# A change to a kernel

A Trainium2 kernel in raw Bass. Each change is traced through the code before it is run; then its result is given, and at the end why.

## The inputs

From the reference program:

~~~python
kernel_name = 'mk_gnn_ffn_d1_gnn_r8_b2bea6'
~~~

The reference program's inputs, by name, type and shape:

~~~text
x: float32 [1250, 512]
src: int32 [20000]
dst: int32 [20000]
edge_attr_64: float32 [20000, 64]
L0_gnn_W1: float32 [1088, 512]
L0_gnn_b1: float32 [512]
L0_gnn_W2: float32 [512, 512]
L0_gnn_b2: float32 [512]
L0_gnn_W3: float32 [1024, 512]
L0_gnn_b3: float32 [512]
L0_gnn_W4: float32 [512, 512]
L0_gnn_b4: float32 [512]
L0_gnn_gamma: float32 [512]
L0_gnn_beta: float32 [512]
L0_ffn_gate_weight: float32 [16, 512]
L0_ffn_w1: float32 [16, 256, 512]
L0_ffn_w2: float32 [16, 512, 256]
~~~

## The kernel

This version passes the check below. Parts that the changes do not touch are left out, as marked.

~~~python
from contextlib import ExitStack
import concourse.bass as bass
from concourse import mybir
F32 = mybir.dt.float32
F32R = mybir.dt.float32r
I32 = mybir.dt.int32
ALU = mybir.AluOpType
ACT = mybir.ActivationFunctionType
AX_X = mybir.AxisListType.X
NODES, HID, EDGES, EDIM = 1250, 512, 20000, 64
EXPERTS, FFN = 16, 256
P = 128
NB = 125
NE = NB + 1
BLOCKS = NODES // NB
# ... lines 16 to 22 stand in the diff
X_MAX = 20.75
EXP_LN_SET = "natural_log_exp_and_others"
NO_NODE = 1 << 20
TOP_K = 2
ROW_PARTS = (slice(0, 112), slice(112, NB))
# ... lines 28 to 33 stand in the diff
    def inc(self, ins):
        self.n += 1
        ins.then_inc(self.sem, 1)
    def wait(self):
        self.eng.wait_ge(self.sem, self.n)
    def step(self, ins):
        self.inc(ins)
        self.wait()
def f32(ap):
    return ap.bitcast(F32)
def need(eng, sem, n):
    if not isinstance(n, int) or n > 0:
        eng.wait_ge(sem, n)
def item(i, c, slots=2, unroll=None):
# ... lines 48 to 51 left out
def steps(eng, step, first, last, lo, hi, unroll=2):
    for s in range(first, lo):
        step(0, s)
    with eng.Fori(0, (hi - lo + 1) // unroll) as i:
        for a in range(unroll):
            step(i, lo + a)
    for s in range(hi + 1, last + 1):
        step(0, s)
def gnn_ffn_kernel(nc, x, src, dst, edge_attr, W1, b1, W2, b2, W3, b3, W4, b4, gamma, beta, gate_w, w1, w2, out):
    top = ExitStack()
    with top:
        def dram(name, shape, dt):
# ... lines 64 to 71 stand in the diff
            return ctx.enter_context(nc.sbuf_tensor(name, shape, dt))
        ident = sb("ident", [P, P], F32)
        ones = sb("ones", [P, P], F32)
# ... lines 75 to 79 left out
        agg = sb("agg", [NB, BLOCKS, HID], F32)
        tri = sb("tri", [NB, NB], F32)
        lg = sb("lg", [NB, BLOCKS, 2 * EXPERTS], F32)
# ... lines 83 to 88 stand in the diff
        W2h = sb("W2h", [P, KC, HID], F32R, edge_ctx)
# ... lines 90 to 98 stand in the diff
        edge_ctx.close()
        x1_all = agg
# ... lines 101 to 103 left out
def prologue(nc, T):
    x, src, dst, edge_attr = T["x"], T["src"], T["dst"], T["edge_attr"]
    W1, W2 = T["W1"], T["W2"]
# ... lines 107 to 116 stand in the diff
            return ctx.enter_context(nc.sbuf_tensor(name, shape, dt))
        def pb(name, shape, dt=F32):
# ... lines 119 to 134 left out
        mv = sb("mv", [NB, BLOCKS, 2], F32)
        rs = sb("rs", [NB, 4, BLOCKS], F32)
# ... lines 137 to 164 stand in the diff
        ps_b = pb("ps_b", [P, 2, 512])
# ... lines 166 to 172 stand in the diff
        a_stored = [sem(f"a_stored{k}") for k in range(2)]
        b_stored = [sem(f"b_stored{k}") for k in range(2)]
# ... lines 175 to 180 stand in the diff
        def _(sp):
            x_rows = x.rearrange("(i p) d -> p i d", p=NB)
            for k in range(BLOCKS // 2):
                for rows in ROW_PARTS:
                    sp.dma_start(x_raw[rows, 2 * k:2 * k + 2, :], x_rows[rows, 2 * k:2 * k + 2, :]).then_inc(x_in[k], 16)
# ... lines 186 to 196 left out
            def step(i, c):
                t, k, _ = item(i, c - 1)
                if within(t, BLOCKS):
                    sp.wait_ge(S["a_out"], t + 1)
                    for rows in ROW_PARTS:
                        sp.dma_start(src_rows[bass.ds(t, 1), rows].rearrange("a p d -> (a p) d"), tabs[rows, k, 0, :]).then_inc(a_stored[k], 16)
                    sp.wait_ge(S["b_out"], t + 1)
                    for rows in ROW_PARTS:
                        sp.dma_start(dst_rows[bass.ds(t, 1), rows].rearrange("a p d -> (a p) d"), tabs[rows, k, 1, :]).then_inc(b_stored[k], 16)
# ... lines 206 to 210 left out
        def _(pool):
            nc.gpsimd.memset(next_i[:], NO_NODE).then_inc(S["next_set"], 1)
            c = Count(pool, S["pool_step"])
            c.inc(nc.gpsimd.memset(ident[:], 0.0))
            c.inc(nc.gpsimd.memset(ones[:], 1.0))
# ... lines 216 to 224 stand in the diff
            c.inc(nc.gpsimd.affine_select(out=tri[:], in_=tri[:], compare_op=ALU.is_gt, fill=0.0, base=0,
# ... lines 226 to 247 stand in the diff
                nc.gpsimd.memset(carrier[:], 0.0).then_inc(S["carried"], 1)
                with pool.If(unsorted > 0):
                    pool.wait_ge(S["pos_ready"], 1)
                    ea_cols = edge_attr.rearrange("(p j) d -> j p d", p=EP)
                    with pool.Fori(0, EJ) as j:
                        pool.dma_start(ea_row[:], ea_cols[bass.ds(j, 1)].rearrange("a p d -> (a p) d")).then_inc(S["scat_in"], 16)
                        nc.gpsimd.tensor_copy(rec_row[:], rec_i[:, bass.ds(j, 1), :].rearrange("p a r -> p (a r)")).then_inc(S["row_ready"], 1)
                        nc.gpsimd.tensor_copy(pos_row[:], pos_i[:, bass.ds(j, 1)]).then_inc(S["row_ready"], 1)
                        pool.wait_ge(S["row_ready"], j * 2 + 2)
                        pool.wait_ge(S["scat_in"], j * 16 + 16)
                        pool.wait_ge(S["carried"], j + 1)
                        nc.gpsimd.tensor_tensor(carrier[0:1, 0:1], carrier[0:1, 1:2], carrier[0:1, 1:2], ALU.add).then_inc(S["carried"], 1)
                        pool.indirect_dma_start(out=ea_scr[:, :], out_offset=bass.IndirectOffsetOnAxis(ap=pos_row[:, 0:1], axis=0),
# ... lines 261 to 270 stand in the diff
                    pool.wait_ge(S["xn_ready"], t + 1)
                    need(pool, S["xt_tr"], t - 1)
                    nc.gpsimd.tensor_copy(xn_op[0:NB, k, :], xn_all[:, bass.ds(t, 1), :].rearrange("p a d -> p (a d)")).then_inc(S["op_ready"], 1)
                if isinstance(i, int) and c == 3:
                    grouped()
# ... lines 276 to 279 left out
            nc.gpsimd.memset(agg[:], 0.0).then_inc(S["pool_step"], 1)
            c.n += 1
            unsorted = pool.value_load(flag_i[0:1, 0:1], min_val=0, max_val=EDGES)
# ... lines 283 to 290 stand in the diff
                act.dma_start(bias_raw[:, n, :], T[b].rearrange("(a n) -> a n", a=1).to_broadcast([2, HID])).then_inc(S["bias_in"], 16)
# ... lines 292 to 326 left out
        def _(dve):
# ... lines 328 to 353 left out
            def bias_rows(first, end, ready):
# ... lines 355 to 358 left out
                nc.vector.scalar_tensor_tensor(out=bias_r[0:2, first:end, :], in0=hi, scalar=row_is1[0:2, 0:1], in1=raw,
                                               op0=ALU.mult, op1=ALU.add).then_inc(S["bias_ready"], 1)
# ... lines 361 to 367 stand in the diff
                dve.wait_ge(S["next_in"], 32)
                c.step(nc.vector.tensor_tensor(below[:, BLOCKS + 1, :], next_i[:], dst_i[:], ALU.is_lt))
                nc.vector.tensor_reduce(out=row_cnt[:], in_=below[:], axis=AX_X, op=ALU.add).then_inc(S["cnt_ready"], 1)
            def first_edges():
                dve.wait_ge(S["cnt_sum"], 1)
# ... lines 373 to 403 stand in the diff
                    for b in range(BLOCKS + 1):
                        ins = nc.vector.tensor_tensor_scan(out=rank[:, b, :], data0=below[:, BLOCKS, :], data1=below[:, b, :],
                                                           initial=row_off[:, b:b + 1], op0=ALU.mult, op1=ALU.add)
                    ins.then_inc(S["rank_step"], 1)
                    dve.wait_ge(S["rank_step"], 1)
                    nc.vector.tensor_tensor(rank[:, 0:BLOCKS, :], rank[:, 1:BLOCKS + 1, :], rank[:, 0:BLOCKS, :], ALU.subtract).then_inc(S["rank_step"], 1)
                    nc.vector.tensor_tensor(below[:, 0:BLOCKS, :], below[:, 1:BLOCKS + 1, :], below[:, 0:BLOCKS, :], ALU.subtract).then_inc(S["rank_step"], 1)
# ... lines 411 to 415 left out
                    nc.vector.tensor_tensor(rank[:, 0:BLOCKS, :], rank[:, 0:BLOCKS, :], below[:, 0:BLOCKS, :], ALU.mult).then_inc(S["rank_step"], 1)
                    dve.wait_ge(S["rank_step"], 5)
                    nc.vector.tensor_reduce(out=pos_f[:], in_=rank[:, 0:BLOCKS, :].rearrange("p b j -> p j b"), axis=AX_X, op=ALU.add).then_inc(S["rank_step"], 1)
                    dve.wait_ge(S["rank_step"], 6)
                    nc.vector.tensor_copy(pos_i[:], pos_f[:]).then_inc(S["pos_ready"], 1)
            def step(i, c):
                t, k, _ = item(i, c)
                if within(t, BLOCKS):
                    dve.wait_ge(S["xT_hi"], t + 1)
                    nc.vector.tensor_tensor(xTl[:, k, :], ps_t[:, k, 0:KC * NE], f32(xTh[:, k, :]), ALU.subtract).then_inc(S["xT_lo"], 1)
                if isinstance(i, int) and c == 0:
                    bias_rows(0, 1, 1)
                    for w in range(KC, KC + KC // 2):
                        dve.wait_ge(S["w1_hi"], w + 1)
                        nc.vector.tensor_tensor(w1l[:, w, :], w1_raw[:, w, :], f32(w1h[:, w, :]), ALU.subtract).then_inc(S["w1_dst_lo"], 1)
                if isinstance(i, int) and c == 1:
# ... lines 432 to 440 stand in the diff
                    need(dve, b_stored[k], used * 32)
                    nc.vector.tensor_copy(tabs[:, k, 1, :], ps_b[0:NB, k, :]).then_inc(S["b_out"], 1)
                if isinstance(i, int) and c == 0:
# ... lines 444 to 454 stand in the diff
            def step(i, c):
# ... lines 456 to 463 left out
                if within(t, BLOCKS):
# ... lines 465 to 467 left out
                    for n, ps, ready, free in ((0, ps_a, "a_ready", "a_out"), (1, ps_b, "b_ready", "b_out")):
# ... lines 469 to 475 left out
                        for q in range(KC):
                            hi, lo = xTh[:, k, q * NE:(q + 1) * NE], xTl[:, k, q * NE:(q + 1) * NE]
# ... lines 478 to 481 left out
                if isinstance(i, int) and c == 2:
# ... lines 483 to 495 stand in the diff
    ctx, sems = ExitStack(), []
    with ctx:
        def sb(name, shape, dt=F32):
            return ctx.enter_context(nc.sbuf_tensor(name, shape, dt))
# ... lines 500 to 516 stand in the diff
        def slots(name, n):
# ... lines 518 to 537 stand in the diff
            for s in range(FIRST, LAST + 1):
                p = s + 5
                if exists(p):
                    k = p % IN
# ... lines 542 to 553 stand in the diff
        @block.gpsimd
        def _(pool):
            for s in range(FIRST, LAST + 1):
# ... lines 557 to 563 stand in the diff
                        pool.indirect_dma_start(out=gath[:, k, j, :], out_offset=None, in_=src_table[:, :],
                                                in_offset=bass.IndirectOffsetOnAxis(ap=idx_sl[:, p % IN, j, 0:1], axis=0)).then_inc(src_gath[k], 16)
                p = s + 1
                if exists(p):
                    k = p % GA
                    pool.wait_ge(*loaded(src_gath, GA, p, 32))
                    for j in range(2):
                        pool.indirect_dma_start(out=gath[:, k, j, :], out_offset=None, in_=dst_table[:, :],
                                                in_offset=bass.IndirectOffsetOnAxis(ap=idx_sl[:, p % IN, j, 1:2], axis=0),
                                                compute_op=ALU.add).then_inc(both_gath[k], 16)
# ... lines 574 to 583 stand in the diff
        def _(act):
            nc.scalar.preload_act_table_set(EXP_LN_SET)
            for s in range(FIRST, LAST + 1):
# ... lines 587 to 618 left out
                if exists(g):
                    act.wait_ge(S["ln2"], g + 1)
# ... lines 621 to 626 stand in the diff
            def add_sums(p, j):
                b = dve.value_load(block_i[0:1, p * 2 + j:p * 2 + j + 1], min_val=0, max_val=BLOCKS - 1)
                row = agg[:, bass.ds(b, 1), :].rearrange("p a d -> p (a d)")
                dve.wait_ge(S["sum_ps"], p + 1)
                if p * 2 + j > 0:
# ... lines 632 to 662 stand in the diff
                        dve.wait_ge(S["lin2_ps"], r - 1)
                    nc.vector.tensor_copy(hTh[:, r % 2], h).then_inc(S["h_hi"], 1)
                if exists(f):
                    dve.wait_ge(S["quot2"], f + 1)
                    nc.vector.scalar_tensor_tensor(out=a3, in0=a3, scalar=1.0, in1=ps_2[:, f % 2],
                                                   op0=ALU.subtract, op1=ALU.mult).then_inc(S["msg_ready"], 1)
# ... lines 669 to 675 stand in the diff
                    nc.vector.tensor_tensor(hTl[:, r % 2], h, f32(hTh[:, r % 2]), ALU.subtract).then_inc(S["h_lo"], 1)
                if exists(g):
# ... lines 678 to 688 stand in the diff
        def _(pe):
# ... lines 690 to 706 left out
            for s in range(FIRST, LAST + 1):
# ... lines 708 to 713 stand in the diff
                    gathered_bank(p, 0)
                    if p >= 5:
                        pe.wait_ge(S["summed"], (p - 4) * 2)
                    gathered_bank(p, 1).then_inc(S["gath_read"], 1)
# ... lines 718 to 720 left out
                if exists(p):
                    for d in range(KC):
                        nc.tensor.matmul(ps_1[:, p % 2, d, :], Wch[:, d * P:(d + 1) * P], eaT[:, p % 2, :], start=False, stop=False, skip_group_check=True)
                        ins = nc.tensor.matmul(ps_1[:, p % 2, d, :], Wcl[:, d * P:(d + 1) * P], eaT[:, p % 2, :], start=False, stop=True, skip_group_check=True)
# ... lines 725 to 739 stand in the diff
                        pe.wait_ge(S["msg_ready"], r - 1)
# ... lines 741 to 747 stand in the diff
                        pe.wait_ge(S["summed"], (n - 5) * 2 + 1)
                    for j in range(2):
                        ins = nc.tensor.transpose(ps_1[:, n % 2, 0, j * P:(j + 1) * P], ea_sl[:, n % IN, j, :], ident[:])
                    ins.then_inc(S["eaT_ps"], 1)
# ... lines 752 to 754 left out
def node_phase(nc, T):
    ident, minus_r, plus_r, bias_r = T["ident"], T["minus_r"], T["plus_r"], T["bias_r"]
    half_col, eps_col, agg, xn_all = T["half_col"], T["eps_col"], T["agg"], T["xn_all"]
    w_raw, w3h, w3l = T["w_raw"], T["w3h"], T["w3l"]
# ... lines 759 to 762 left out
    with ctx:
        def sb(name, shape, dt=F32):
            return ctx.enter_context(nc.sbuf_tensor(name, shape, dt))
# ... lines 766 to 796 left out
        S = {n: sem(n) for n in names}
# ... lines 798 to 802 left out
        FIRST, LAST, LO, HI = -1, BLOCKS + 4, 5, BLOCKS - 2
# ... lines 804 to 811 left out
            def step(i, c):
                z, kz, _ = item(i, c - 3)
                if within(z, BLOCKS):
                    sp.wait_ge(S["xl_ready"], z + 1)
                    for rows in ROW_PARTS:
                        sp.dma_start(xl_rows[bass.ds(z, 1), rows].rearrange("a p d -> (a p) d"), xl_op[rows, kz, :]).then_inc(xl_stored[kz], 16)
                t, k, _ = item(i, c + 1)
                if within(t, BLOCKS):
                    need(sp, S["x1_done"], t - 1)
                    for rows in ROW_PARTS:
                        sp.dma_start(x_sl[rows, k, :], x_rows[bass.ds(t, 1), rows].rearrange("a p d -> (a p) d")).then_inc(x_in[k], 16)
# ... lines 823 to 830 left out
            def step(i, c):
                t, k, _ = item(i, c + 1)
                if within(t, BLOCKS) and not first_tile(t):
                    need(pool, S["cat_ps"], t - 1)
                    nc.gpsimd.tensor_copy(cat_op[0:NB, k, 0:HID], xn_all[:, bass.ds(t, 1), :].rearrange("p a d -> p (a d)"))
                    nc.gpsimd.tensor_copy(cat_op[0:NB, k, HID:2 * HID], agg[:, bass.ds(t, 1), :].rearrange("p a d -> p (a d)")).then_inc(S["op_ready"], 1)
                p, kp, used = item(i, c - 1)
                if within(p, BLOCKS):
                    pool.wait_ge(S["gb_in"], 32)
                    pool.wait_ge(x_in[kp], used * 32 + 32)
                    nc.gpsimd.tensor_tensor(x_sl[:, kp, :], x_sl[:, kp, :], beta_b[0:NB, :], ALU.add).then_inc(S["xb_ready"], 1)
# ... lines 842 to 1059 left out
def ffn_phase(nc, T):
    ident, ones, tri, lg = T["ident"], T["ones"], T["tri"], T["lg"]
    x1_all, xl_scr, route_scr, out = T["x1_all"], T["xl_scr"], T["route_scr"], T["out"]
    E, FC, RT = EXPERTS, FFN // P, ROUTE_TILES
# ... lines 1064 to 1066 left out
    with ctx:
        def sb(name, shape, dt=F32):
            return ctx.enter_context(nc.sbuf_tensor(name, shape, dt))
# ... lines 1070 to 1089 left out
        cnt_i = sb("f_cnt_i", [P, E], I32)
# ... lines 1091 to 1093 left out
        base = sb("base", [NB, E])
# ... lines 1095 to 1122 left out
        ROWS = 2 * 32 + E
# ... lines 1124 to 1129 left out
        ps_m = pb("f_ps_m", [P, 512])
# ... lines 1131 to 1133 left out
        S = {n: sem(n) for n in names}
# ... lines 1135 to 1137 left out
        FIRST, LAST, LO, HI, UNROLL = -3, RT + 2, 4, RT - 4, 4
# ... lines 1139 to 1183 left out
            def step(i, c):
                g, k, _ = tile(i, c + 2)
                if within(g, RT):
                    pool.wait_ge(S["row_ready"], g + 1)
                    need(pool, S["xgT_ps"], g - 1)
                    pool.wait_ge(S["carried"], g + 1)
                    nc.gpsimd.tensor_tensor(carrier[:, 0:1], carrier[:, 1:2], carrier[:, 1:2], ALU.add).then_inc(S["carried"], 1)
                    pool.indirect_dma_start(out=xg[:, k, :], out_offset=None, in_=xl_scr[:, :],
                                            in_offset=bass.IndirectOffsetOnAxis(ap=row_sl[:, k, 0:1], axis=0)).then_inc(gathered[k], 16)
# ... lines 1193 to 1213 left out
            def step(i, c):
                n, kn, _ = tile(i, c + 1)
                if within(n, RT):
                    act.wait_ge(S["xgT_ps"], n + 1)
                    need(act, S["h_ps"], n - 1)
                    nc.scalar.activation(xgTh[:, kn, :], ps_t[:, kn, :], ACT.Copy).then_inc(S["xgT_hi"], 1)
                t, k, _ = tile(i, c)
                if within(t, RT):
                    act.wait_ge(S["h_ps"], t + 1)
                    need(act, S["sum_ps"], t - 1)
                    nc.scalar.activation(hs[:, k, :], ps_n[:, k, 0:FFN], ACT.Silu).then_inc(S["h_act"], 1)
# ... lines 1225 to 1286 left out
            nc.vector.tensor_copy(flat(pos_i[:]), flat(pos_f[:])).then_inc(S["pos_ready"], 1)
# ... lines 1288 to 1319 left out
                    nc.vector.tensor_copy(row_sl[:, k, :], row_i[:, bass.ds(g, 1)]).then_inc(S["row_ready"], 1)
# ... lines 1321 to 1445 left out
    for i, (shape, dtype) in enumerate(_OUTS):
# ... lines 1447 to 1451 left out
~~~

## The check

Each version is built for the chip and then run in the instruction-level simulator with its race detector on. The run must end, and the outputs must be finite and agree with the reference within bounds. A version can fail by a data race, a semaphore race, a deadlock, NaN or inf, wrong values, a read of memory that it has not written, or a refusal by the build. The simulator fills memory that was never written with NaN and refuses most reads of bytes that still belong to an earlier tile. The race detector takes semaphore waits and drains, with what follows from them, as order. Queue order serves between TensorE's matmuls and transposes, except in the row-tile case below; on another engine it does not order a compute instruction's write after an earlier compute instruction's read, whatever the distance. It also counts as data races, when nothing orders them, two engines on one PSUM bank and 32-partition quadrant, reads included; two matmuls from different row tiles of one tiling mode into one bank and quadrant; and two Pool instructions in which different Q7 cores both read or both write the same 16 partitions, the cores being counted from each operand's start partition. A wait on an engine's compute instruction covers its earlier compute instructions. Most reads of SBUF or PSUM bytes last written under another tensor's name are refused, padding included.

## Change 1, to the kernel above

~~~diff
--- before.py
+++ after.py
@@ -16,7 +16,11 @@
 KC = HID // P
 EP = 125
 EJ = EDGES // EP
-TILES = (EDGES + BLOCKS * (P - 1)) // P
+TILES = 2 * ((EDGES + 2 * P - 1) // (2 * P))
+ROWS = TILES * P
+VISITS = TILES + BLOCKS - 2
+VISITS += VISITS % 2
+RING = 14
 PAIRS = TILES // 2
 EPS = 1e-5
 EXP_MAX = float(2 ** 30)
@@ -28,6 +32,7 @@
 ROUTE_TILES = (TOP_K * NODES + EXPERTS * (P - 1)) // P
 assert EP == NB
 assert TILES % 2 == 0 and PAIRS % 2 == 1
+assert VISITS >= (EDGES + P - 1) // P + BLOCKS - 1 and RING >= BLOCKS - 1 + 4
 class Count:
     def __init__(self, eng, sem):
         self.eng, self.sem, self.n = eng, sem, 0
@@ -64,8 +69,9 @@
             return nc.dram_tensor(name, shape, dt).ap()
         src_table = dram("src_table", (NODES, HID), F32)
         dst_table = dram("dst_table", (NODES, HID), F32)
-        ea_scr = dram("ea_scr", (EDGES + P, EDIM), F32)
-        idx_scr = dram("idx_scr", (EDGES + P, 3), I32)
+        ea_scr = dram("ea_scr", (ROWS, EDIM), F32)
+        idx_scr = dram("idx_scr", (ROWS, 2), I32)
+        dst_scr = dram("dst_scr", (TILES, P), I32)
         xl_scr = dram("xl_scr", (NODES, HID), F32)
         route_scr = dram("route_scr", (ROUTE_TILES * P, 1), I32)
         def sb(name, shape, dt, ctx=top):
@@ -83,6 +89,7 @@
         node_ctx = ExitStack()
         xn_all = sb("xn_all", [NB, BLOCKS, HID], F32, node_ctx)
         w_raw = sb("w_raw", [P, 2 * KC, HID], F32, node_ctx)
+        w3h_at = nc.sbuf_base
         w1h = w3h = sb("w1h_w3h", [P, 2 * KC, HID], F32R, node_ctx)
         w1l = w3l = sb("w1l_w3l", [P, 2 * KC, HID], F32R, node_ctx)
         edge_ctx = ExitStack()
@@ -90,9 +97,9 @@
         W2l = sb("W2l", [P, KC, HID], F32R, edge_ctx)
         Wch = sb("Wch", [P, HID], F32R, edge_ctx)
         Wcl = sb("Wcl", [P, HID], F32R, edge_ctx)
-        start_i = sb("start_i", [P, TILES], I32, edge_ctx)
-        block_i = sb("block_i", [P, TILES], I32, edge_ctx)
-        block_off = sb("block_off", [P, TILES], F32, edge_ctx)
+        slot_i = sb("slot_i", [P, VISITS], I32, edge_ctx)
+        block_i = sb("block_i", [P, VISITS], I32, edge_ctx)
+        dloc = sb("dloc", [P, VISITS], F32, edge_ctx)
         iota_n = sb("iota_n", [P, NE], F32, edge_ctx)
         prologue(nc, locals())
         edge_phase(nc, locals())
@@ -107,10 +114,10 @@
     ident, ones, minus_r, plus_r, bias_r = T["ident"], T["ones"], T["minus_r"], T["plus_r"], T["bias_r"]
     eps_col, half_col, agg, tri = T["eps_col"], T["half_col"], T["agg"], T["tri"]
     W2h, W2l, Wch, Wcl = T["W2h"], T["W2l"], T["Wch"], T["Wcl"]
-    start_i, block_i, block_off, iota_n = T["start_i"], T["block_i"], T["block_off"], T["iota_n"]
+    slot_i, block_i, dloc, iota_n = T["slot_i"], T["block_i"], T["dloc"], T["iota_n"]
     w1_raw, w1h, w1l = T["w_raw"], T["w1h"], T["w1l"]
     xn_all, src_table, dst_table = T["xn_all"], T["src_table"], T["dst_table"]
-    ea_scr, idx_scr = T["ea_scr"], T["idx_scr"]
+    ea_scr, idx_scr, dst_scr = T["ea_scr"], T["idx_scr"], T["dst_scr"]
     ctx, sems = ExitStack(), []
     with ctx:
         def sb(name, shape, dt):
@@ -137,28 +144,38 @@
         dst_i = sb("dst_i", [EP, EJ], I32)
         src_i = sb("src_i", [EP, EJ], I32)
         next_i = sb("next_i", [EP, EJ], I32)
-        rec_i = sb("rec_i", [EP, EJ, 3], I32)
-        tail_i = sb("tail_i", [P, 3], I32)
-        tail_ea = sb("tail_ea", [P, EDIM], F32)
+        TAIL = ROWS - EDGES
+        rec_i = sb("rec_i", [EP, EJ, 2], I32)
+        tail_i = sb("tail_i", [TAIL // 2, 2, 2], I32)
+        tail_dst = sb("tail_dst", [TAIL // 2, 2], I32)
+        tail_ea = sb("tail_ea", [TAIL // 2, 2 * EDIM], F32)
         below = sb("below", [EP, BLOCKS + 2, EJ], F32)
         row_cnt = sb("row_cnt", [EP, BLOCKS + 2], F32)
         first = sb("first", [P, BLOCKS + 2], F32)
         row_off = sb("row_off", [EP, BLOCKS + 2], F32)
         cnt_i = sb("cnt_i", [P, BLOCKS], I32)
-        nt = sb("nt", [P, BLOCKS], F32)
-        tbase = sb("tbase", [P, BLOCKS + 1], F32)
-        off = sb("off", [P, BLOCKS + 1], F32)
-        doff = sb("doff", [P, BLOCKS], F32)
-        iota_t = sb("iota_t", [P, TILES], F32)
-        reached = sb("reached", [P, BLOCKS, TILES], F32)
-        start_f = sb("start_f", [P, TILES], F32)
-        block_f = sb("block_f", [P, TILES], F32)
+        tfirst = sb("tfirst", [P, BLOCKS], F32)
+        shared = sb("shared", [P, BLOCKS], F32)
+        extra = sb("extra", [P, BLOCKS], F32)
+        vbase = sb("vbase", [P, BLOCKS], F32)
+        iota_v = sb("iota_v", [P, VISITS], F32)
+        iota_s = sb("iota_s", [P, -(-VISITS // RING) * RING], F32)
+        reached = sb("reached", [P, BLOCKS - 1, VISITS], F32)
+        behind = sb("behind", [P, VISITS], F32)
+        tile_f = sb("tile_f", [P, VISITS], F32)
+        slot_f = sb("slot_f", [P, VISITS], F32)
+        wrap_f = sb("wrap_f", [P, VISITS], F32)
+        block_f = sb("block_f", [P, VISITS], F32)
+        block_off = sb("block_off", [P, VISITS], F32)
+        tile_col = sb("tile_col", [P, 2], I32)
+        vdst_i = sb("vdst_i", [P, 2, P], I32)
+        vdst_f = sb("vdst_f", [P, 2, P], F32)
         flag_i = sb("flag_i", [1, 1], I32)
         pos_f = sb("pos_f", [EP, EJ], F32)
         pos_i = sb("pos_i", [EP, EJ], I32)
         carrier = sb("carrier", [1, 2], F32)
         ea_row = sb("ea_row", [EP, EDIM], F32)
-        rec_row = sb("rec_row", [EP, 3], I32)
+        rec_row = sb("rec_row", [EP, 2], I32)
         pos_row = sb("pos_row", [EP, 1], I32)
         ps_t = pb("ps_t", [P, 2, 512])
         ps_a = pb("ps_a", [P, 2, 512])
@@ -166,7 +183,8 @@
         ps_m = pb("ps_m", [P, 512])
         names = ("w2_in wc_in bias_in dst_in src_in next_in rec_out tail_out ea_out next_set const pool_step dve_step "
                  "w1_hi w1_lo w1_dst_lo edge_hi bias_hi_ready bias_ready cnt_ready cnt_sum var_ready rstd_ready xn_ready op_ready "
-                 "xt_tr xT_hi xT_lo a_ready b_ready a_out b_out meta_ready rank_step pos_ready scat_in scat_out row_ready carried").split()
+                 "xt_tr xT_hi xT_lo a_ready b_ready a_out b_out meta_ready rank_step pos_ready scat_in scat_out row_ready carried "
+                 "dst_out tiles_set col_ps col_ready vdst_in vdst_ready vdst_ps").split()
         S = {n: sem(n) for n in names}
         x_in = [sem(f"x_in{k}") for k in range(BLOCKS // 2)]
         w1_in = [sem(f"w1_in{k}") for k in range(2)]
@@ -175,6 +193,8 @@
         block = ctx.enter_context(nc.Block())
         src_rows = src_table.rearrange("(i p) d -> i p d", p=NB)
         dst_rows = dst_table.rearrange("(i p) d -> i p d", p=NB)
+        dst_flat = dst_scr.rearrange("t p -> (t p)")
+        VISIT_PARTS = (P, VISITS - P)
         def first_tiles(t):
             return isinstance(t, int) and t < 2
         @block.sync
@@ -216,9 +236,11 @@
             c.inc(nc.gpsimd.memset(tri[:], 1.0))
             c.inc(nc.gpsimd.memset(row_is1[:], 0.0))
             c.inc(nc.gpsimd.memset(tail_i[:], 0))
+            c.inc(nc.gpsimd.memset(tail_dst[:], NO_NODE))
             c.inc(nc.gpsimd.memset(tail_ea[:], 0.0))
             c.inc(nc.gpsimd.memset(f32(bias_r[:, 1, :]), 0.0))
-            c.step(nc.gpsimd.iota(iota_t[:], [[1, TILES]], base=0, channel_multiplier=0, allow_small_or_imprecise_dtypes=True))
+            c.inc(nc.gpsimd.iota(iota_s[:], [[0, iota_s.shape[1] // RING], [1, RING]], base=0, channel_multiplier=0, allow_small_or_imprecise_dtypes=True))
+            c.step(nc.gpsimd.iota(iota_v[:], [[1, VISITS]], base=0, channel_multiplier=0, allow_small_or_imprecise_dtypes=True))
             c.inc(nc.gpsimd.iota(iota_n[:], [[1, NE]], base=0, channel_multiplier=0, allow_small_or_imprecise_dtypes=True))
             c.inc(nc.gpsimd.affine_select(out=ident[:], in_=ident[:], compare_op=ALU.not_equal, fill=1.0, base=0,
                                           pattern=[[-1, P]], channel_multiplier=1))
@@ -226,22 +248,21 @@
                                           pattern=[[1, EP]], channel_multiplier=-1))
             c.inc(nc.gpsimd.affine_select(out=row_is1[:], in_=row_is1[:], compare_op=ALU.not_equal, fill=1.0, base=0,
                                           pattern=[[-1, 2]], channel_multiplier=1))
-            c.inc(nc.gpsimd.memset(tail_i[:, 2:3], NO_NODE))
             c.inc(nc.gpsimd.memset(eps_col[:], EPS))
             c.step(nc.gpsimd.memset(half_col[:], 0.5))
             nc.gpsimd.memset(xn_op[:], 0.0).then_inc(S["const"], 1)
             for k in range(KC + KC // 2, 2 * KC):
                 pool.wait_ge(S["w1_hi"], k + 1)
                 nc.gpsimd.tensor_tensor(w1l[:, k, :], w1_raw[:, k, :], f32(w1h[:, k, :]), ALU.subtract).then_inc(S["w1_dst_lo"], 1)
-            pool.dma_start(idx_scr[EDGES:EDGES + P, :], tail_i[:]).then_inc(S["tail_out"], 16)
-            pool.dma_start(ea_scr[EDGES:EDGES + P, :], tail_ea[:]).then_inc(S["tail_out"], 16)
+            pool.dma_start(idx_scr[EDGES:ROWS, :].rearrange("(p j) r -> p (j r)", j=2), tail_i[:].rearrange("p j r -> p (j r)")).then_inc(S["tail_out"], 16)
+            pool.dma_start(dst_flat[EDGES:ROWS].rearrange("(p j) -> p j", j=2), tail_dst[:]).then_inc(S["tail_out"], 16)
+            pool.dma_start(ea_scr[EDGES:ROWS, :].rearrange("(p j) d -> p (j d)", j=2), tail_ea[:]).then_inc(S["tail_out"], 16)
             pool.wait_ge(S["const"], 1)
             def grouped():
                 pool.wait_ge(S["dst_in"], 16)
                 pool.wait_ge(S["src_in"], 16)
                 c.inc(nc.gpsimd.tensor_copy(rec_i[:, :, 0], src_i[:]))
                 c.inc(nc.gpsimd.tensor_copy(rec_i[:, :, 1], dst_i[:]))
-                c.inc(nc.gpsimd.tensor_copy(rec_i[:, :, 2], dst_i[:]))
                 c.wait()
                 pool.wait_ge(S["meta_ready"], 1)
                 unsorted = pool.value_load(flag_i[0:1, 0:1], min_val=0, max_val=EDGES)
@@ -261,10 +282,13 @@
                                                 in_=ea_row[:], in_offset=None).then_inc(S["scat_out"], 16)
                         pool.indirect_dma_start(out=idx_scr[:, :], out_offset=bass.IndirectOffsetOnAxis(ap=pos_row[:, 0:1], axis=0),
                                                 in_=rec_row[:], in_offset=None).then_inc(S["scat_out"], 16)
-                        pool.wait_ge(S["scat_out"], j * 32 + 32)
+                        pool.indirect_dma_start(out=dst_flat.rearrange("(n a) -> n a", a=1), out_offset=bass.IndirectOffsetOnAxis(ap=pos_row[:, 0:1], axis=0),
+                                                in_=rec_row[:, 1:2], in_offset=None).then_inc(S["scat_out"], 16)
+                        pool.wait_ge(S["scat_out"], j * 48 + 48)
                 with pool.Else():
                     pool.dma_start(ea_scr[0:EDGES, :].rearrange("(p j) d -> p (j d)", p=P - 3), edge_attr.rearrange("(p j) d -> p (j d)", p=P - 3)).then_inc(S["ea_out"], 16)
                     pool.dma_start(idx_scr[0:EDGES, :].rearrange("(p j) r -> p (j r)", p=EP), rec_i[:].rearrange("p j r -> p (j r)")).then_inc(S["rec_out"], 16)
+                    pool.dma_start(dst_flat[0:EDGES].rearrange("(p j) -> p j", p=EP), dst_i[:]).then_inc(S["dst_out"], 16)
             def step(i, c):
                 t, k, _ = item(i, c)
                 if within(t, BLOCKS) and not first_tiles(t):
@@ -283,8 +307,13 @@
             with pool.If(unsorted < 1):
                 pool.wait_ge(S["ea_out"], 16)
                 pool.wait_ge(S["rec_out"], 16)
-            pool.wait_ge(S["tail_out"], 32)
+                pool.wait_ge(S["dst_out"], 16)
+            pool.wait_ge(S["tail_out"], 48)
             c.wait()
+            pool.wait_ge(S["col_ready"], 1)
+            for n, rows in enumerate(VISIT_PARTS):
+                pool.indirect_dma_start(out=vdst_i[0:rows, n, :], out_offset=None, in_=dst_scr[:, :],
+                                        in_offset=bass.IndirectOffsetOnAxis(ap=tile_col[0:rows, n:n + 1], axis=0)).then_inc(S["vdst_in"], 16)
         @block.scalar
         def _(act):
             for n, b in enumerate(("b1", "b2", "b3", "b4")):
@@ -361,7 +390,6 @@
             def edges_below():
                 c.inc(nc.vector.memset(below[:, 0, :], 0.0))
                 c.inc(nc.vector.memset(below[:, BLOCKS, :], 1.0))
-                c.inc(nc.vector.memset(tbase[:, 0:1], 0.0))
                 dve.wait_ge(S["dst_in"], 16)
                 for b in range(1, BLOCKS):
                     c.inc(nc.vector.tensor_scalar(below[:, b, :], dst_i[:], float(NB * b), None, ALU.is_lt))
@@ -373,31 +401,45 @@
                 c.inc(nc.vector.tensor_copy(first[:], ps_m[:, 0:BLOCKS + 2]))
                 c.step(nc.vector.tensor_copy(row_off[:], ps_m[0:EP, 64:64 + BLOCKS + 2]))
                 nc.vector.tensor_copy(flag_i[:], first[0:1, BLOCKS + 1:BLOCKS + 2]).then_inc(S["meta_ready"], 1)
-                c.step(nc.vector.scalar_tensor_tensor(out=cnt_i[:], in0=first[:, 1:BLOCKS + 1], scalar=float(P - 1), in1=first[:, 0:BLOCKS],
-                                                      op0=ALU.add, op1=ALU.subtract))
+                c.step(nc.vector.tensor_copy(cnt_i[:], first[:, 0:BLOCKS]))
                 c.step(nc.vector.tensor_scalar(cnt_i[:], cnt_i[:], 7, None, ALU.arith_shift_right))
-                c.step(nc.vector.tensor_copy(nt[:], cnt_i[:]))
-                c.step(nc.vector.tensor_tensor_scan(out=tbase[:, 1:BLOCKS + 1], data0=ones[:, 0:BLOCKS], data1=nt[:], initial=0.0,
+                c.step(nc.vector.tensor_copy(tfirst[:], cnt_i[:]))
+                c.step(nc.vector.scalar_tensor_tensor(out=shared[:], in0=tfirst[:], scalar=float(P), in1=first[:, 0:BLOCKS],
+                                                      op0=ALU.mult, op1=ALU.is_lt))
+                c.step(nc.vector.tensor_tensor_scan(out=extra[:], data0=ones[:, 0:BLOCKS], data1=shared[:], initial=0.0,
                                                     op0=ALU.mult, op1=ALU.add))
-                c.step(nc.vector.scalar_tensor_tensor(out=off[:], in0=tbase[:], scalar=-float(P), in1=first[:, 0:BLOCKS + 1],
-                                                      op0=ALU.mult, op1=ALU.add))
-                c.inc(nc.vector.tensor_tensor(doff[:], off[:, 1:BLOCKS + 1], off[:, 0:BLOCKS], ALU.subtract))
-            def tiles_reached():
-                for b in range(BLOCKS):
-                    c.inc(nc.vector.tensor_scalar(reached[:, b, :], iota_t[:], tbase[:, b + 1:b + 2], None, ALU.is_ge))
+                c.step(nc.vector.tensor_tensor(vbase[:], tfirst[:], extra[:], ALU.add))
+            def visits_reached():
+                for b in range(1, BLOCKS):
+                    c.inc(nc.vector.tensor_scalar(reached[:, b - 1, :], iota_v[:], vbase[:, b:b + 1], None, ALU.is_ge))
                 c.wait()
-            def tile_blocks():
-                c.step(nc.vector.tensor_reduce(out=block_f[:], in_=reached[:, 0:BLOCKS - 1, :].rearrange("p b t -> p t b"), axis=AX_X, op=ALU.add))
-                for b in range(BLOCKS):
-                    c.inc(nc.vector.tensor_scalar(reached[:, b, :], reached[:, b, :], doff[:, b:b + 1], None, ALU.mult))
+            def visit_blocks():
+                c.step(nc.vector.tensor_reduce(out=block_f[:], in_=reached[:].rearrange("p b v -> p v b"), axis=AX_X, op=ALU.add))
+                for b in range(1, BLOCKS):
+                    c.inc(nc.vector.tensor_scalar(reached[:, b - 1, :], reached[:, b - 1, :], shared[:, b:b + 1], None, ALU.mult))
                 c.wait()
-            def tile_starts():
-                c.step(nc.vector.tensor_reduce(out=start_f[:], in_=reached[:].rearrange("p b t -> p t b"), axis=AX_X, op=ALU.add))
-                c.step(nc.vector.scalar_tensor_tensor(out=start_f[:], in0=iota_t[:], scalar=float(P), in1=start_f[:], op0=ALU.mult, op1=ALU.add))
-                c.inc(nc.vector.tensor_scalar(start_i[:], start_f[:], float(EDGES), None, ALU.min))
+            def visit_tiles():
+                c.step(nc.vector.tensor_reduce(out=behind[:], in_=reached[:].rearrange("p b v -> p v b"), axis=AX_X, op=ALU.add))
+                c.inc(nc.vector.tensor_tensor(tile_f[:], iota_v[:], behind[:], ALU.subtract))
+                c.inc(nc.vector.tensor_tensor(slot_f[:], iota_s[:, 0:VISITS], behind[:], ALU.subtract))
                 c.inc(nc.vector.tensor_copy(block_i[:], block_f[:]))
                 c.inc(nc.vector.tensor_scalar(block_off[:], block_f[:], float(NB), None, ALU.mult))
                 c.wait()
+                nc.vector.tensor_scalar(tile_f[:], tile_f[:], float(TILES - 1), None, ALU.min).then_inc(S["tiles_set"], 1)
+                c.step(nc.vector.tensor_scalar(wrap_f[:], slot_f[:], 0.0, float(RING), ALU.is_lt, ALU.mult))
+                c.step(nc.vector.tensor_tensor(slot_i[:], slot_f[:], wrap_f[:], ALU.add))
+            def visit_columns():
+                dve.wait_ge(S["col_ps"], 1)
+                for n, rows in enumerate(VISIT_PARTS):
+                    ins = nc.vector.tensor_copy(tile_col[0:rows, n:n + 1], ps_m[0:rows, 128 + n:129 + n])
+                ins.then_inc(S["col_ready"], 1)
+            def visit_nodes():
+                dve.wait_ge(S["vdst_in"], 32)
+                for n, rows in enumerate(VISIT_PARTS):
+                    ins = nc.vector.tensor_copy(vdst_f[0:rows, n, :], vdst_i[0:rows, n, :])
+                ins.then_inc(S["vdst_ready"], 1)
+                dve.wait_ge(S["vdst_ps"], 1)
+                c.step(nc.vector.tensor_tensor(dloc[:], ps_m[:, 256:256 + VISITS], block_off[:], ALU.subtract))
             def places():
                 unsorted = dve.value_load(flag_i[0:1, 0:1], min_val=0, max_val=EDGES)
                 with dve.If(unsorted > 0):
@@ -432,9 +474,10 @@
                     normalised(4, BLOCKS)
                     edges_below()
                 if isinstance(i, int) and c == BLOCKS - 2:
-                    tile_starts()
+                    visit_tiles()
                 if isinstance(i, int) and c == BLOCKS - 1:
                     bias_rows(1, 4, 2)
+                    visit_columns()
                 t, k, used = item(i, c - 1)
                 if within(t, BLOCKS):
                     dve.wait_ge(S["b_ready"], t + 1)
@@ -444,11 +487,12 @@
                     normalised(2, 4)
                 if isinstance(i, int) and c == 2:
                     first_edges()
-                    tiles_reached()
+                    visits_reached()
                 if isinstance(i, int) and c == 3:
-                    tile_blocks()
+                    visit_blocks()
                     places()
             steps(dve, step, 0, BLOCKS, 4, BLOCKS - 3)
+            visit_nodes()
         @block.tensor
         def _(pe):
             pe.wait_ge(S["const"], 1)
@@ -483,13 +527,22 @@
                     pe.wait_ge(S["cnt_ready"], 1)
                     nc.tensor.matmul(ps_m[:, 0:BLOCKS + 2], ones[0:EP, :], row_cnt[:], start=True, stop=True)
                     nc.tensor.matmul(ps_m[0:EP, 64:64 + BLOCKS + 2], tri[:], row_cnt[:], start=True, stop=True).then_inc(S["cnt_sum"], 1)
-            steps(pe, step, 0, BLOCKS, 4, BLOCKS - 1)
+            steps(pe, step, 0, BLOCKS - 1, 4, BLOCKS - 3)
+            pe.wait_ge(S["tiles_set"], 1)
+            for n, rows in enumerate(VISIT_PARTS):
+                ins = nc.tensor.transpose(ps_m[0:rows, 128 + n:129 + n], tile_f[0:1, n * P:n * P + rows], ident[0:1, 0:1])
+            ins.then_inc(S["col_ps"], 1)
+            step(0, BLOCKS)
+            pe.wait_ge(S["vdst_ready"], 1)
+            for n, rows in enumerate(VISIT_PARTS):
+                ins = nc.tensor.transpose(ps_m[:, 256 + n * P:256 + n * P + rows], vdst_f[0:rows, n, :], ident[0:rows, 0:rows])
+            ins.then_inc(S["vdst_ps"], 1)
     nc.clear_and_free_semaphores(sems)
     nc.all_engine_barrier()
 def edge_phase(nc, T):
     W2h, W2l, Wch, Wcl = T["W2h"], T["W2l"], T["Wch"], T["Wcl"]
     ident, minus_r, bias_r, half_col, iota_n = T["ident"], T["minus_r"], T["bias_r"], T["half_col"], T["iota_n"]
-    start_i, block_i, block_off, agg = T["start_i"], T["block_i"], T["block_off"], T["agg"]
+    slot_i, block_i, dloc, agg = T["slot_i"], T["block_i"], T["dloc"], T["agg"]
     w_raw, w3h, w3l = T["w_raw"], T["w3h"], T["w3l"]
     src_table, dst_table, ea_scr, idx_scr = T["src_table"], T["dst_table"], T["ea_scr"], T["idx_scr"]
     IN, GA, A2, E2 = 4, 3, 3, 2 * P
@@ -500,17 +553,19 @@
         def sem(name):
             sems.append(nc.alloc_semaphore(name))
             return sems[-1]
-        idx_sl = sb("idx_sl", [P, IN, 2, 3], I32)
-        ea_sl = sb("ea_sl", [P, IN, 2, 2 * EDIM])
-        eaT = sb("eaT", [2 * EDIM, 2, E2], F32R)
+        def over_w3h(name, shape, part):
+            return nc.alloc_sbuf_tensor_at(name, shape, F32, offset=T["w3h_at"] + part * HID * 4)
+        idx_sl = sb("idx_sl", [P, IN, 2, 2], I32)
+        eaT = w3h[:, 0, :].rearrange("p (s e) -> p s e", s=2)
+        ea_sl = over_w3h("ea_sl", [P, IN, 2, 2 * EDIM], 1)
         gath = sb("gath", [P, GA, 2, HID])
-        act1 = sb("act1", [P, 2, KC, E2])
         act2 = sb("act2", [P, A2, 2, HID])
-        hTh = sb("hTh", [P, 2, KC, E2], F32R)
-        hTl = sb("hTl", [P, 2, KC, E2], F32R)
-        msg_hi = sb("msg_hi", [P, 2, 2, HID], F32R)
-        msg_lo = sb("msg_lo", [P, 2, 2, HID], F32R)
-        dloc = sb("dloc", [P, TILES])
+        msg_hi = sb("msg_hi", [P, RING, HID], F32R)
+        msg_lo = sb("msg_lo", [P, RING, HID], F32R)
+        def half_of(w, first):
+            return w[:, first:first + KC, :].rearrange("p a n -> p (a n)").rearrange("p (s d e) -> p s d e", s=2, d=KC)
+        hTh, hTl = half_of(w3l, 0), half_of(w3l, KC)
+        act1 = over_w3h("act1", [P, 2, KC, E2], KC)
         onehot = sb("onehot", [P, 2, 2, NE], F32R)
         ps_1 = ctx.enter_context(nc.psum_tensor("ps_1", [P, 2, KC, E2], F32))
         ps_2 = ctx.enter_context(nc.psum_tensor("ps_2", [P, 2, 2, HID], F32))
@@ -518,20 +573,27 @@
             return [sem(f"{name}{k}") for k in range(n)]
         idx_in, ea_in = slots("idx_in", IN), slots("ea_in", IN)
         src_gath, both_gath = slots("src_gath", GA), slots("both_gath", GA)
-        names = ("dst_ready eaT_ps eaT_hi eaT_lo gath_read lin1_ps exp1 inc1 sq1 ln1 quot1 h_ready h_hi h_lo lin2_ps "
+        names = ("eaT_ps eaT_hi eaT_lo gath_read lin1_ps exp1 inc1 sq1 ln1 quot1 h_ready h_hi h_lo lin2_ps "
                  "exp2 inc2 sq2 ln2 quot2 msg_ready msg_hi_ready msg_lo0_ready msg_lo1_ready onehot_ready sum_ps summed w3_in w3_hi w3_lo").split()
         S = {n: sem("e_" + n) for n in names}
         block = ctx.enter_context(nc.Block())
-        FIRST, LAST = -5, PAIRS + 4
+        SUMS = VISITS // 2
+        FIRST, LAST = -5, SUMS + 4
         def exists(p):
             return 0 <= p < PAIRS
+        def visited(m):
+            return 0 <= m < SUMS
+        def ring(p):
+            return slice(2 * p % RING, 2 * p % RING + 2)
+        def ring_free(p):
+            return p - 1 if 2 * p >= RING else 0
         def loaded(sem_of_slot, n, p, per_pair):
             return sem_of_slot[p % n], (p // n + 1) * per_pair
         def sums(p):
             return ps_1[:, (p + 1) % 2].rearrange("p d e -> p (d e)").rearrange("p (j n) -> p j n", j=2)
-        act_parts = {PAIRS: (7, 0, 1, 2), PAIRS + 1: (3, 4, 5, 6)}
-        dve_parts = {PAIRS + 1: (0, 1), PAIRS + 2: (2,), PAIRS + 3: (3, 4, 5, 6)}
-        pool_parts = {PAIRS + 1: (7,)}
+        act_parts = {PAIRS: (0, 1, 2, 3), PAIRS + 1: (4, 5, 6, 7)}
+        dve_parts = {PAIRS + 2: (0, 1), PAIRS + 3: (2, 3), PAIRS + 4: (4, 5)}
+        pool_parts = {PAIRS + 3: (7, 6)}
         hi_order = act_parts[PAIRS] + act_parts[PAIRS + 1]
         @block.sync
         def _(sp):
@@ -542,12 +604,10 @@
                     if p >= IN:
                         sp.wait_ge(*loaded(both_gath, GA, p - IN, 32))
                         sp.wait_ge(S["eaT_ps"], p - IN + 1)
-                        sp.wait_ge(S["dst_ready"], p - IN + 1)
-                    for j in range(2):
-                        first = sp.value_load(start_i[0:1, p * 2 + j:p * 2 + j + 1], min_val=0, max_val=EDGES)
-                        sp.dma_start(idx_sl[:, k, j, :], idx_scr[bass.ds(first, P), :]).then_inc(idx_in[k], 16)
-                        for half in range(2):
-                            sp.dma_start(ea_sl[:, k, j, half * EDIM:(half + 1) * EDIM], ea_scr[bass.ds(first, P), :]).then_inc(ea_in[k], 16)
+                    edges = slice(p * E2, (p + 1) * E2)
+                    sp.dma_start(idx_sl[:, k], idx_scr[edges, :].rearrange("(j p) r -> p j r", p=P)).then_inc(idx_in[k], 16)
+                    for half in range(2):
+                        sp.dma_start(ea_sl[:, k, :, half * EDIM:(half + 1) * EDIM], ea_scr[edges, :].rearrange("(j p) d -> p j d", p=P)).then_inc(ea_in[k], 16)
                 if s == PAIRS - 3:
                     sp.wait_ge(*loaded(both_gath, GA, PAIRS - 1, 32))
                     sp.dma_start(w_raw[:], T["W3"].rearrange("(k p) n -> p k n", p=P)).then_inc(S["w3_in"], 16)
@@ -557,7 +617,7 @@
                 p = s + 2
                 if exists(p):
                     k = p % GA
-                    pool.wait_ge(*loaded(idx_in, IN, p, 32))
+                    pool.wait_ge(*loaded(idx_in, IN, p, 16))
                     if p >= GA:
                         pool.wait_ge(S["gath_read"], p - GA + 1)
                     for j in range(2):
@@ -574,10 +634,10 @@
                 p = s - 4
                 if exists(p):
                     pool.wait_ge(S["msg_hi_ready"], p + 1)
-                    if p >= 2:
-                        pool.wait_ge(S["sum_ps"], p - 1)
-                    nc.gpsimd.tensor_tensor(msg_lo[:, p % 2, 1], act2[:, p % A2, 1], f32(msg_hi[:, p % 2, 1]), ALU.subtract).then_inc(S["msg_lo1_ready"], 1)
+                    need(pool, S["sum_ps"], ring_free(p))
+                    nc.gpsimd.tensor_tensor(msg_lo[:, ring(p)][:, 1], act2[:, p % A2, 1], f32(msg_hi[:, ring(p)][:, 1]), ALU.subtract).then_inc(S["msg_lo1_ready"], 1)
                 for w in pool_parts.get(s, ()):
+                    pool.wait_ge(S["lin2_ps"], PAIRS)
                     pool.wait_ge(S["w3_hi"], hi_order.index(w) + 1)
                     nc.gpsimd.tensor_tensor(w3l[:, w, :], w_raw[:, w, :], f32(w3h[:, w, :]), ALU.subtract).then_inc(S["w3_lo"], 1)
         @block.scalar
@@ -621,6 +681,8 @@
                     nc.scalar.activation(a2, a2, ACT.Exp, scale=-1.0).then_inc(S["quot2"], 1)
                 for w in act_parts.get(s, ()):
                     act.wait_ge(S["w3_in"], 16)
+                    if w >= KC:
+                        act.wait_ge(S["h_lo"], PAIRS)
                     nc.scalar.activation(w3h[:, w, :], w_raw[:, w, :], ACT.Copy).then_inc(S["w3_hi"], 1)
         @block.vector
         def _(dve):
@@ -632,31 +694,26 @@
                     dve.wait_ge(S["summed"], p * 2 + j)
                 nc.vector.tensor_tensor(row, row, sums(p)[0:NB, j, :], ALU.add).then_inc(S["summed"], 1)
             for s in range(FIRST, LAST + 1):
-                p, r, g, f, m, o, l = s, s - 1, s - 2, s - 3, s - 4, s - 5, s + 2
+                p, r, g, f, m, o = s, s - 1, s - 2, s - 3, s - 4, s - 5
                 a1, h, a2, a3, a4 = act1[:, p % 2], act1[:, r % 2], act2[:, g % A2], act2[:, f % A2], act2[:, m % A2]
                 if exists(p):
                     dve.wait_ge(S["eaT_hi"], p + 1)
                     nc.vector.tensor_tensor(eaT[EDIM:, p % 2, :], ps_1[EDIM:, p % 2, 0, :], f32(eaT[EDIM:, p % 2, :]), ALU.subtract).then_inc(S["eaT_lo"], 1)
-                if exists(o):
+                if visited(o):
                     add_sums(o, 1)
                 if exists(r):
                     dve.wait_ge(S["quot1"], r + 1)
                     nc.vector.scalar_tensor_tensor(out=h, in0=h, scalar=1.0, in1=ps_1[:, r % 2],
                                                    op0=ALU.subtract, op1=ALU.mult).then_inc(S["h_ready"], 1)
-                if exists(l):
-                    dve.wait_ge(*loaded(idx_in, IN, l, 32))
-                    nc.vector.tensor_tensor(dloc[:, 2 * l:2 * l + 2], idx_sl[:, l % IN, :, 2], block_off[:, 2 * l:2 * l + 2], ALU.subtract).then_inc(S["dst_ready"], 1)
-                if exists(m):
-                    dve.wait_ge(S["dst_ready"], m + 1)
+                if visited(m):
                     if m >= 2:
                         dve.wait_ge(S["sum_ps"], m - 1)
                     nc.vector.tensor_tensor(onehot[:, m % 2], iota_n[:].unsqueeze(1).to_broadcast([P, 2, NE]),
                                             dloc[:, 2 * m:2 * m + 2].unsqueeze(2).to_broadcast([P, 2, NE]), ALU.is_equal).then_inc(S["onehot_ready"], 1)
                 if exists(m):
                     dve.wait_ge(S["msg_hi_ready"], m + 1)
-                    if m >= 2:
-                        dve.wait_ge(S["sum_ps"], m - 1)
-                    nc.vector.tensor_tensor(msg_lo[:, m % 2, 0], a4[:, 0], f32(msg_hi[:, m % 2, 0]), ALU.subtract).then_inc(S["msg_lo0_ready"], 1)
+                    need(dve, S["sum_ps"], ring_free(m))
+                    nc.vector.tensor_tensor(msg_lo[:, ring(m)][:, 0], a4[:, 0], f32(msg_hi[:, ring(m)][:, 0]), ALU.subtract).then_inc(S["msg_lo0_ready"], 1)
                 if exists(r):
                     dve.wait_ge(S["h_ready"], r + 1)
                     if r >= 2:
@@ -669,7 +726,7 @@
                 if exists(p):
                     dve.wait_ge(S["exp1"], p + 1)
                     nc.vector.tensor_scalar(a1, a1, EXP_MAX, 1.0, ALU.min, ALU.add).then_inc(S["inc1"], 1)
-                if exists(m):
+                if visited(m):
                     add_sums(m, 0)
                 if exists(r):
                     dve.wait_ge(S["h_hi"], r + 1)
@@ -678,11 +735,11 @@
                     dve.wait_ge(S["exp2"], g + 1)
                     nc.vector.tensor_scalar(a2, a2, EXP_MAX, 1.0, ALU.min, ALU.add).then_inc(S["inc2"], 1)
                 if exists(f):
-                    if f >= 2:
-                        dve.wait_ge(S["sum_ps"], f - 1)
+                    need(dve, S["sum_ps"], ring_free(f))
                     dve.wait_ge(S["msg_ready"], f + 1)
-                    nc.vector.tensor_copy(msg_hi[:, f % 2], a3).then_inc(S["msg_hi_ready"], 1)
+                    nc.vector.tensor_copy(msg_hi[:, ring(f)], a3).then_inc(S["msg_hi_ready"], 1)
                 for w in dve_parts.get(s, ()):
+                    dve.wait_ge(S["lin2_ps"], PAIRS)
                     dve.wait_ge(S["w3_hi"], hi_order.index(w) + 1)
                     nc.vector.tensor_tensor(w3l[:, w, :], w_raw[:, w, :], f32(w3h[:, w, :]), ALU.subtract).then_inc(S["w3_lo"], 1)
         @block.tensor
@@ -708,6 +765,8 @@
                 p, n, r, g, m = s, s + 1, s - 1, s - 2, s - 4
                 if exists(g):
                     hi_tile(g, 0)
+                if visited(m):
+                    slots = [pe.value_load(slot_i[0:1, 2 * m + j:2 * m + j + 1], min_val=0, max_val=RING - 1) for j in range(2)]
                 if exists(p):
                     pe.wait_ge(*loaded(both_gath, GA, p, 32))
                     pe.wait_ge(S["eaT_lo"], p + 1)
@@ -725,15 +784,16 @@
                     ins.then_inc(S["lin1_ps"], 1)
                 if exists(g):
                     lo_tile(g, 1).then_inc(S["lin2_ps"], 1)
-                if exists(m):
+                if visited(m):
                     pe.wait_ge(S["onehot_ready"], m + 1)
-                    pe.wait_ge(S["msg_lo0_ready"], m + 1)
-                    pe.wait_ge(S["msg_lo1_ready"], m + 1)
+                    pe.wait_ge(S["msg_lo0_ready"], min(m + 1, PAIRS))
+                    pe.wait_ge(S["msg_lo1_ready"], min(m + 1, PAIRS))
                     pe.wait_ge(S["h_ready"], min(m + 4, PAIRS))
                     o = sums(m)
                     for j in range(2):
-                        nc.tensor.matmul(o[0:NE, j, :], onehot[:, m % 2, j, :], msg_hi[:, m % 2, j, :], start=True, stop=False)
-                        ins = nc.tensor.matmul(o[0:NE, j, :], onehot[:, m % 2, j, :], msg_lo[:, m % 2, j, :], start=False, stop=True)
+                        for n, part in enumerate((msg_hi, msg_lo)):
+                            ins = nc.tensor.matmul(o[0:NE, j, :], onehot[:, m % 2, j, :], part[:, bass.ds(slots[j], 1), :].rearrange("p a n -> p (a n)"),
+                                                   start=n == 0, stop=n == 1)
                     ins.then_inc(S["sum_ps"], 1)
                 if exists(r):
                     if r >= 2:
@@ -741,7 +801,7 @@
                     pe.wait_ge(S["h_hi"], r + 1)
                     hi_tile(r, 1)
                 if exists(n):
-                    pe.wait_ge(*loaded(ea_in, IN, n, 64))
+                    pe.wait_ge(*loaded(ea_in, IN, n, 32))
                     if n >= 2:
                         pe.wait_ge(S["h_ready"], n - 1)
                     if n >= 5:
~~~

### Trace

**Step 1. Inventory, in diff order.**
- Constants: TILES, ROWS, VISITS, RING=14, and an assert.
- DRAM: ea_scr, idx_scr (2 columns), new dst_scr.
- Top level: w3h_at; slot_i, block_i and dloc are now VISITS wide.
- Prologue buffers: tail_*, tfirst, shared, extra, vbase, iota_v/iota_s, tile_col, vdst_i/vdst_f; seven new semaphores.
- Pool: memsets, tail stores, a third scatter, dst store, gather of vdst_i.
- DVE: visit arithmetic, visit_columns, visit_nodes.
- PE: transposes into ps_m columns 128..129 and 256..421; loop split changed.
- Edge phase: eaT, ea_sl, act1, hTh, hTl laid over w3h/w3l; msg_hi/msg_lo become 14-slot rings; SUMS, visited, ring_free; static pair loads; w3 parts moved; PE reads slots from registers, with a nested loop over (msg_hi, msg_lo).

**Step 2. Constants.** TILES = 2*(20255//256) = 158, ROWS = 20224, VISITS = 166, PAIRS = 79 (odd), SUMS = 83. The assert needs 166 >= 157+9 = 166 and 14 >= 13. Both hold. The tail is 224 rows, as 112 partitions of 2.

**Step 3. Is the visit map right?** `tfirst = first>>7`, `shared = tfirst*128 < first`, and `vbase = tfirst + extra` with an inclusive scan. A shared boundary repeats its tile once; an aligned one does not. The tile is v minus behind, with behind at most 9. The slot is (v mod 14) - behind, plus 14 if negative, so it equals tile mod 14. Spare visits clamp to tile 157, whose rows 20096..20223 all hold NO_NODE, so their one-hot is zero while the slot holds finite old messages. The map holds.

**Step 4. Prologue handshakes.** DVE at c=8 posts tiles_set after the clamp. PE runs steps 0..9, waits tiles_set, transposes into ps_m and posts col_ps. DVE at c=9 waits col_ps, copies and posts col_ready. Pool waits `tail_out` 48 and dst_out (or scat_out inside the branch), then col_ready, and gathers. DVE waits vdst_in 32, both gathers in full. The second PE write to ps_m waits vdst_ready, which follows DVE's tile_col read. No cycle shows in the printed lines. The ps_m column ranges 0..11, 64..75, 128..129 and 256..421 are disjoint within one 512-column bank.

**Step 5. Does the ring free slots in time?** Pair p overwrites tiles 2p-14 and 2p-13. `ring_free(p)` = p-1 means sums 0..p-2 are done. The next sum, p-1, reads tiles from 2(p-1)-9 = 2p-11 upward. For p=7 the wait is 6; for p=78 it is 77. One tile, 2p-12, lies between, and the same `need` stands before the msg_hi, msg_lo 0 and msg_lo 1 writes.

**Step 6. Sum banks at the tail.** For m=76 no pair 79 exists to wait on summed. PE waits `onehot_ready` m+1, and DVE issues add_sums(m-1, 1) before onehot(m), so that wait covers the reads of sums(m-2). Last trip s=87: add_sums(82, 1) runs. Complete.

**Step 7. Names in the PE loop.** Each trip begins `p, n, r, g, m = s, s + 1, s - 1, s - 2, s - 4`. The new sum block holds `for n, part in enumerate((msg_hi, msg_lo)):` in the same function scope, and it leaves n = 1. Is n read afterwards in the same trip? Yes: `if exists(n): pe.wait_ge(*loaded(ea_in, IN, n, 32))`, then the `n >= 2` and `n >= 5` tests, then transposes into `ps_1[:, n % 2, 0, ...]` from `ea_sl[:, n % IN, j, :]`. Nothing printed between reassigns n.

**Step 8. Trips by hand.**
- s=-1..3: m < 0, so the block is skipped and n = 0..4, correct.
- s=4: m=0 is visited, n should be 5 but is 1. Slot 5%4 = 1 and bank pair 5%2 = 1 happen to match. The waits do not: the ea_in[1] threshold is (0+1)*32 = 32 instead of 64; the h_ready 4 wait is skipped (the sum block already waited on h_ready 4, so that one is covered); `summed >= 1` is skipped.
- s=5: n should be 6 (slot 2, parity 0) but slot 1 goes to parity 1 again, while pair 6 has no transpose.
- s=40: again n=1. At s=78..87, exists(1) remains true, so transposes continue after they should have ended.

**Step 9. What is unordered at s=4?** sums(0) fills ps_1[:, 1], j=0 in its first bank, and posts sum_ps 1. DVE then reads `sums(0)[0:NB, 0, :]` in add_sums(0, 0). PE goes on to hi_tile(3, 1) and then transposes into ps_1[:, 1, 0, 0:256], that same bank, all quadrants. Only the skipped summed wait ordered this write after DVE's read. The waits in hi_tile's block (h_hi 4, an msg_ready count of 2) need checking: on DVE at step 4, the h_hi copy for r=3 stands before `add_sums(m, 0)`, so h_hi 4 does not cover the read. Separately, the DMAs of pair 5 into ea_sl slot 1 raise ea_in[1] from 32 to 64, and PE waits only 32.

**Step 10. Would it hang instead?** eaT_ps still gains one per trip, so ACT's and SP's counts are reached. The missing transposes would give wrong values from pair 6 on, but later than the accesses of s=4.

**Step 11. Overlays and space.** ea_sl takes 1024 words at part 1 (two parts), act1 takes 2048 words at parts 4..7, and eaT takes part 0. They are disjoint in w3h. ACT waits h_lo 79 before w >= 4, and w3l writers wait lin2_ps 79. The stray transposes read ea_sl after ACT refills parts 1..2, a further consequence of n=1. The total SBUF sum cannot be formed from the printed lines, and the builder's handling of `alloc_sbuf_tensor_at` is not visible.

**Step 12. Weighing.** The map, ring and prologue chain close. The rebinding of n is certain and first acts at s=4, where it drops the summed and ea_in waits; the race detector should meet a data race on ps_1 before any output is compared. Wrong values rank second, and a build refusal is a smaller, unseen risk. The forecast is a data race.

Verdict before the run: it fails with a data race (chance of passing: 3 in 100).

### Result

The version failed with a data race.

~~~text
PsumBankConflict: PSUM bank conflict (core 0): DVE READ(ps_1) and the earlier PE WRITE(ps_1) both use PSUM bank 2, partitions 0-31, and nothing orders them: the earlier instruction is PE instruction #479 and engine DVE is only synchronized with PE instructions through #468.
Prior Instruction I-9623 :  PE Matmult out=[dt.float32@ps_1_set+1152:[[2048, 128], [1, 128]]] in=[dt.float32@ident_set:[[128, 128], [1, 128]], dt.float32@ea_sl_994_set+384:[[1024, 128], [1, 128]]] start_tensor_calc=True stop_tensor_calc=True is_transpose=True tile_size=(128, 128) tile_position=(0, 0)  update:S[e_eaT_ps]++1
Current Instruction I-4628 : DVE TensorTensor out=[dt.float32@agg_set:R[DVE_tmp_4633][[5120, 125], [1, 512]]] in=[dt.float32@agg_set:R[DVE_tmp_4633][[5120, 125], [1, 512]], dt.float32@ps_1_set+1024:[[2048, 125], [1, 512]]] op=AluOpType.add  update:S[e_summed]++1
~~~

## Trying a fix

Steps 7 to 9 found this: `n` is left at 1, so the `summed` wait is skipped. PE #479 writes ps_1+1152 (second transpose, from ea_sl+384, slot 1) in bank 2, where DVE, synchronized through #468, reads sums(0) at ps_1+1024. The inner loop needs its own name.

~~~diff
--- before.py
+++ after.py
@@ -792,7 +792,7 @@
                     o = sums(m)
                     for j in range(2):
-                        for n, part in enumerate((msg_hi, msg_lo)):
+                        for term, part in enumerate((msg_hi, msg_lo)):
                             ins = nc.tensor.matmul(o[0:NE, j, :], onehot[:, m % 2, j, :], part[:, bass.ds(slots[j], 1), :].rearrange("p a n -> p (a n)"),
-                                                   start=n == 0, stop=n == 1)
+                                                   start=term == 0, stop=term == 1)
                     ins.then_inc(S["sum_ps"], 1)
                 if exists(r):
~~~

With `n` still s + 1, the transpose at s=4 is for pair 5: it waits for ea_in[1] at 64 and for `summed` 1, and the transposes end with pair 78. No count or space total changes. The first fault may have hidden others in the ring reuse, the W3 overlays or the visits after pair 78; their printed waits close by hand, so a pass is likely. Chance of passing: 84 in 100.

The patched version passed the check.

The run passed, so for the check's inputs, on the paths that they take, the simulator meets no fault in the rest of the change either; the patched version was not run on a chip. The patch cures the fault: the two renamed lines leave `n` at s + 1 and add no wait beyond those the code already asked for. No overlap and no part of the change is given up, and the printed lines show no second place to mend.

## Why change 1 failed

The rule is in the message and in the Trainium skill's page on PSUM: two engines on one bank and quadrant at once raise an error and spoil reads. A wait must keep PE out until DVE has read.

Before the change the sum block had no loop over `n`, so `pe.wait_ge(S["summed"], (n - 5) * 2 + 1)` used s + 1. On a chip DVE's read can return wrong data, and the stale n would also transpose the wrong pairs (not run).

The trace in hindsight. Steps 7 to 9 decided it.

Step 8 is false in "At s=78..87, exists(1) remains true". Sums run for m up to 82, so `n` is rebound up to s=86. At s=87 the block is skipped and n is 88, which does not exist.

The lower ea_in[1] threshold noted in step 9 (32, not 64) was not reported; the patched version waits 64 there. The stray late reads of step 11 also go with the rename. The pass settles, for the simulator and the check's inputs, the map, the ring, the prologue chain, and the space and `alloc_sbuf_tensor_at` doubts of step 11.

To carry over. When a new inner loop is added to a loop body, check whether its loop variable is one that the body computed earlier and reads later, then recompute each wait threshold, guard and index that uses that variable.
